# A change to a kernel

A Trainium2 kernel in Tile for eight cores. Each change is traced through the code before it is run; then its result is given, and at the end why.

## The inputs

From the reference program:

~~~python
kernel_name = 'mk_adaln_d1_jaxref_r4_6d898b'
~~~

The reference program's inputs, by name, type and shape, before any split over the cores:

~~~text
L0_attn_x: bfloat16 [2, 2048, 256]
L0_attn_qkv_w: bfloat16 [768, 256]
L0_attn_qkv_b: bfloat16 [768]
L0_attn_proj_w: bfloat16 [256, 256]
L0_attn_proj_b: bfloat16 [256]
L0_ffn_gate_w: bfloat16 [8, 256]
L0_ffn_gate_b: bfloat16 [8]
L0_ffn_expert_bias: bfloat16 [8]
L0_ffn_w1: bfloat16 [8, 256, 1024]
L0_ffn_b1: bfloat16 [8, 1024]
L0_ffn_w2: bfloat16 [8, 1024, 256]
L0_ffn_b2: bfloat16 [8, 256]
L0_c: bfloat16 [2, 256]
L0_wmod: bfloat16 [256, 1536]
~~~

## The kernel

This version passes the check below. Parts that the changes do not touch are left out, as marked.

~~~python
from collections import deque
from contextlib import ExitStack
import ml_dtypes
import numpy as np
import concourse.bass as bass
from concourse import mybir
F32 = mybir.dt.float32
BF16 = mybir.dt.bfloat16
F16 = mybir.dt.float16
I32 = mybir.dt.int32
U32 = mybir.dt.uint32
U16 = mybir.dt.uint16
ALU = mybir.AluOpType
ACT = mybir.ActivationFunctionType
AX = mybir.AxisListType
N = 2048
D = 256
H = 16
HD = 16
E = 8
DFF = 1024
NQ = 512
NB = 4
NSEL = 6
NG = E + 1
LMIN = 1e-30
OFF = 240.0
GAPMAX = 500.0
def input_shard_spec():
    return {"L0_attn_x": ("core_a", None, None), "L0_c": ("core_a", None)}
def _tables():
    pos = np.arange(N, dtype=np.float64)
    inv = 1.0 / 10000.0 ** (np.arange(0, HD, 2, dtype=np.float64) / HD)
    ang = pos[None, :] * np.repeat(inv, 2)[:, None]
    cos, sin = np.cos(ang), np.sin(ang)
    sgn = np.where(np.arange(HD) % 2 == 0, -1.0, 1.0)[:, None]
    t = np.stack([np.tile(cos, (8, 1)), np.tile(sgn * sin, (8, 1))], 1)
    return np.concatenate([t, t], 2).astype(np.float16)
def _consts():
# ... lines 40 to 52 left out
    iota = np.tile(np.arange(8, dtype=np.float32), (128, 1))
# ... lines 54 to 58 left out
    slots = np.tile(np.arange(128 * NG), (128, 1)).astype(np.float16)
    return c16, cb, c32, cl, slots
def kernel(tc, ins, outs):
# ... lines 62 to 78 left out
    with ExitStack() as es:
# ... lines 80 to 84 left out
        ps_s = es.enter_context(tc.psum_pool(name="ps_s", bufs=2))
        ps_o = es.enter_context(tc.psum_pool(name="ps_o", bufs=1))
        ps_m = es.enter_context(tc.psum_pool(name="ps_m", bufs=2))
        ps_a = es.enter_context(tc.psum_pool(name="ps_a", bufs=1))
        turn = [0]
        def mm_tile(shape, dt=F32, name="mm"):
            if turn[0] is not None:
                turn[0] += 1
                if turn[0] % 3 == 0:
                    return ps_a.tile(shape, dt, name="acc", tag="acc")
            return ps_m.tile(shape, dt, name=name, tag="mm")
        def big_tile(shape, dt=F32):
            return ps_s.tile(shape, dt, name="S", tag="S")
        xts = [(cp if i == 0 else ep).tile([128, 4, D], BF16, name="xt%d" % i, bufs=1) for i in range(4)]
        tab = ep.tile([128, 2, N], F16, name="tab", bufs=1)
        joff = (pid % 4) * 512
        def load_x(i):
            off = ((pid + i) % 4) * 512
            nc.sync.dma_start(out=xts[i][:],
                              in_=x[0, bass.ds(off, 512), :].rearrange("(t p) d -> p t d", p=128))
        def load_tab(i):
            nc.sync.dma_start(out=tab[:, :, 512 * i:512 * i + 512], in_=tab_d[:, :, bass.ds(joff + 512 * i, 512)])
        ct = cp.tile([128, 2], BF16, name="ct")
        nc.scalar.dma_start(out=ct[:], in_=c.rearrange("o (k p) -> p (o k)", p=128))
        load_x(0)
        wmA = ep.tile([128, 2, 512], BF16, name="wmA", bufs=1)
        nc.scalar.dma_start(out=wmA[:], in_=wmod[:, 0:512].rearrange("(k p) n -> p k n", p=128))
        cb = cp.tile([128, 520], BF16, name="cb")
        nc.scalar.dma_start(out=cb[:], in_=cb_d[:, :])
        c16 = cp.tile([128, 396], F16, name="c16")
        nc.scalar.dma_start(out=c16[:], in_=c16_d[:, :])
        qw = ep.tile([128, 6, D], BF16, name="qw", bufs=1)
# ... lines 117 to 119 left out
        qb = cp.tile([128, 6], BF16, name="qb")
# ... lines 121 to 129 left out
        c32 = cp.tile([128, 146], F32, name="c32")
        ident, segc, iota = c32[:, 0:128], c32[:, 128:129], c32[:, 129:137]
        slotc = c32[:, 137:146]
        cl = cp.tile([128, 256], BF16, name="cl")
        ltri, onesb = cl[:, 0:128], cl[:, 128:256]
        slots, xw, every, perms, xnb = [], [], [], [], []
        kk = cp.tile([128, 4, N], F16, name="kk")
        va = cp.tile([128, 16, H, 17], BF16, name="va")
        w1t = [cp.tile([128, 2, DFF], BF16, name="w1_%d" % e) for e in range(4)]
        w2t = [cp.tile([128, 8, D], BF16, name="w2_%d" % e) for e in range(4)]
        hz = cp.tile([128, 512], BF16, name="hz")
        phalf = cp.tile([128, 64], F32, name="phalf")
        sil = cp.tile([128, 2], F32, name="sil")
        th = cp.tile([128, 2], F32, name="th")
        sp = cp.tile([128, 2, 2], BF16, name="sp")
        def silu():
            nc.vector.tensor_scalar(out=th[:], in0=th[:], scalar1=1.0, scalar2=0.5, op0=ALU.add, op1=ALU.mult)
            nc.vector.tensor_mul(sil[:], th[:], ct[:])
            nc.vector.tensor_copy(sp[:, :, 0], sil[:])
            nc.vector.tensor_sub(sp[:, :, 1], sil[:], sp[:, :, 0])
        mcol = cp.tile([128, 4, 2], F32, name="mcol")
        def mod_cols(wm, base, at):
            mps = mm_tile([128, 2, 2, 2])
            for w in range(2):
                for oc in range(2):
                    for kc in range(2):
                        o = base + w * 256 + oc * 128
                        nc.tensor.matmul(mps[:, w, oc, :], lhsT=wm[:, kc, o:o + 128], rhs=sp[:, kc, :],
                                         start=(kc == 0), stop=(kc == 1))
            nc.vector.tensor_reduce(out=mcol[:, at:at + 2, :], in_=mps[:], axis=AX.X, op=ALU.add)
            nc.vector.tensor_scalar(out=mcol[:, at + 1, :], in0=mcol[:, at + 1, :], scalar1=1.0, scalar2=None, op0=ALU.add)
        sa, ca1, sb, cb1 = (mcol[:, i, :] for i in range(4))
        wqk = ep.tile([128, 2, 2, 2, 2, 128], F16, name="wqk", bufs=1)
        bqk = cp.tile([128, 2, 2, 2], F32, name="bqk")
        wv = ep.tile([128, 2, D], F16, name="wv", bufs=1)
        def prep_qk(w, hf):
            p_ = big_tile([128, 2, 256])
            for kc in range(2):
                nc.tensor.matmul(p_[:, kc, :], lhsT=qw[:, 2 * w + hf, kc * 128:(kc + 1) * 128], rhs=cb[:, 0:256],
                                 start=True, stop=True)
            nc.scalar.copy(out=wqk[:, :, w, hf], in_=p_[:].rearrange("p k (s f) -> p k s f", s=2))
        def prep_mm1():
            p_ = big_tile([128, 2, 2, 256])
            for w in range(2):
                for kc in range(2):
                    nc.tensor.matmul(p_[:, w, kc, :], lhsT=qw[:, 2 * w + 1, kc * 128:(kc + 1) * 128], rhs=cb[:, 0:256],
                                     start=True, stop=True)
            return p_
        def prep_copy1(p_):
            for w in range(2):
                nc.scalar.copy(out=wqk[:, :, w, 1], in_=p_[:, w].rearrange("p k (s f) -> p k s f", s=2))
        def prep_bias():
            bps = mm_tile([128, 2, 2, 2])
            for w in range(2):
                for hf in range(2):
                    for s in range(2):
                        nc.tensor.matmul(bps[:, w, hf, s:s + 1], lhsT=cb[:, s * 128:(s + 1) * 128],
                                         rhs=qb[:, 2 * w + hf: 2 * w + hf + 1], start=True, stop=True)
            nc.vector.tensor_copy(bqk[:], bps[:])
        def prep_v():
            p_ = big_tile([128, 2, 256], BF16)
            for kc in range(2):
                for rt in range(2):
                    nc.tensor.transpose(p_[:, kc, rt * 128:(rt + 1) * 128], qw[:, 4 + rt, kc * 128:(kc + 1) * 128], identb)
            nc.scalar.copy(out=wv[:], in_=p_[:])
        hT = ep.tile([128, 2, N], F16, name="hT", bufs=1)
        kpk = cp.tile([128, 2, N], F16, name="kpk")
        qpk = cp.tile([128, 2, NQ], F16, name="qpk")
        qq = cp.tile([128, NB, 4, 128], F16, name="qq")
        def ln_stats(src, n, tag):
            st = wp.tile([128, n, 6], F32, name=tag + "st")
            mv = wp.tile([128, n, 2], F32, name=tag + "mv")
            for t in range(n):
                nc.vector.bn_stats(out=st[:, t, :], in_=src[:, t, :])
            for t in range(n):
                nc.vector.bn_aggr(out=mv[:, t, :], in_=st[:, t, :])
            rs = wp.tile([128, n], F32, name=tag + "rs")
            nc.vector.tensor_scalar(out=rs[:], in0=mv[:, :, 1], scalar1=1e-5, scalar2=None, op0=ALU.add)
            nc.gpsimd.tensor_tensor(out=rs[:], in0=rs[:], in1=phalf[:, 32:32 + n], op=ALU.pow)
            return mv, rs
        lns = {}
        def do_stats(i):
            lns[i] = ln_stats(xts[i][:], 4, "a")
        def do_norm(i):
            mv, rs = lns[i]
            hn = ep.tile([128, 4, D], F16, name="hn")
            for t in range(4):
                nc.vector.tensor_scalar(out=hn[:, t, :], in0=xts[i][:, t, :], scalar1=mv[:, t, 0:1],
                                        scalar2=rs[:, t:t + 1], op0=ALU.subtract, op1=ALU.mult)
            lns[i] = []
            for kc in range(2):
                p_ = mm_tile([128, 512], F16)
                for t in range(4):
                    nc.tensor.transpose(p_[:, t * 128:(t + 1) * 128], hn[:, t, kc * 128:(kc + 1) * 128], ident16)
                lns[i].append(p_)
        def do_hT(i):
            for kc in range(2):
                nc.scalar.activation(out=hT[:, kc, 512 * i:512 * i + 512], in_=lns[i][kc][:], func=ACT.Identity,
                                     scale=ca1[:, kc:kc + 1], bias=sa[:, kc:kc + 1])
        ropes = {}
        def rope_mm(w, hf, i, big=True):
            raw = ep.tile([128, 2, 512], F16, name="raw", bufs=3)
            if big:
                p_ = big_tile([128, 2, 512])
                ps = [p_[:, s, :] for s in range(2)]
            else:
                ps = [mm_tile([128, 512])[:] for s in range(2)]
            for s in range(2):
# ... lines 238 to 243 left out
        def rope_rot(w, hf, i, dst, sq, e1=None, e2=None):
            raw = ropes[w, hf, i]
            (e1 or nc.vector).tensor_mul(sq, raw[:, 0, :], raw[:, 0, :])
            if e2 is not None:
                e2.tensor_mul(raw[:, 0, :], raw[:, 0, :], tab[:, 0, 512 * i:512 * i + 512])
                e2.tensor_mul(raw[:, 1, :], raw[:, 1, :], tab[:, 1, 512 * i:512 * i + 512])
            else:
                nc.vector.tensor_mul(raw[:], raw[:], tab[:, :, 512 * i:512 * i + 512])
            (e2 or nc.vector).tensor_add(dst, raw[:, 0, :], raw[:, 1, :])
        ksqs = {}
        def k_rot(i, hf, e1=None):
            cols = slice(512 * i, 512 * i + 512)
            ksqs[i] = ep.tile([128, 512], BF16, name="ksq")
            rope_rot(1, hf, i, kpk[:, hf, cols], ksqs[i][:], e1)
            for gg in range(2):
                for j in range(4):
                    nc.sync.dma_start(out=kk[32 * j:32 * j + 16, 2 * hf + gg, cols],
                                      in_=kpk[64 * gg + 16 * j:64 * gg + 16 * j + 16, hf, cols])
        def k_norm(i, nps):
            ksv = ksqs[i][:].rearrange("p (i s) -> p s i", s=16)
            for s in range(16):
                nc.tensor.matmul(nps[:, 32 * i:32 * i + 32], lhsT=bnb[:, 128 - s:256 - s], rhs=ksv[:, s, :],
                                 start=(s == 0), stop=(s == 15))
        def do_q(hf):
            rope_mm(0, hf, 0)
            rope_rot(0, hf, 0, qpk[:, hf, :], qsq[:, hf, :])
        qsq = cp.tile([128, 2, NQ], BF16, name="qsq")
        def do_v(i):
            p_ = big_tile([128, 4, 256])
            for t in range(4):
                kt = 4 * i + t
                for kc in range(2):
                    nc.tensor.matmul(p_[:, t, :], lhsT=hT[:, kc, kt * 128:(kt + 1) * 128], rhs=wv[:, kc, :],
                                     start=(kc == 0), stop=(kc == 1))
            nc.scalar.copy(out=va[:, 4 * i:4 * i + 4, :, 0:16], in_=p_[:].rearrange("p t (h d) -> p t h d", h=H))
        kbds = [cp.tile([128, 8, 16 * NSEL], F16, name="kbd%d" % hf) for hf in range(2)]
        t2s = [cp.tile([128, 8], F32, name="t2_%d" % hf) for hf in range(2)]
        def sel_keys(hf, nps):
            top = wp.tile([128, 8], F32, name="top")
            tix = wp.tile([128, 8], U32, name="tix")
            nc.vector.max_with_indices(top[:], tix[:], nps[:])
            gix = wp.tile([128, NSEL], U16, name="gix")
            nc.vector.tensor_scalar(out=gix[:], in0=tix[:, 0:NSEL], scalar1=16.0, scalar2=segc, op0=ALU.mult, op1=ALU.add)
            ksel = wp.tile([128, 16 * NSEL], F16, name="ksel")
            rest = wp.tile([128, 1], F32, name="rest")
            nc.gpsimd.tensor_tensor(out=rest[:], in0=top[:, NSEL:NSEL + 1], in1=phalf[:, 0:1], op=ALU.pow)
            yield
            pick = nc.gpsimd.indirect_copy(ksel[:], kpk[:, hf, :], gix[:], i_know_this_is_slow=True)
            if hf == 1:
                tc.hold_ready_signals([list(range(8))], pick.ins)
            tcol = wp.tile([128, 128], F32, name="tcol")
            nc.vector.tensor_copy(tcol[:], rest[:].to_broadcast([128, 128]))
            t_ = mm_tile([128, 8, 16])
            nc.tensor.matmul(t_[:], lhsT=tcol[:], rhs=ident, start=True, stop=True)
            nc.vector.tensor_reduce(out=t2s[hf][:], in_=t_[:], axis=AX.X, op=ALU.max)
            yield
# ... lines 300 to 303 left out
        def spread_q(qbd, g, src):
            nc.vector.tensor_mul(qbd[:, g], src.unsqueeze(1).to_broadcast([128, 4, 128]),
                                 m4.unsqueeze(2).to_broadcast([128, 4, 128]))
        qbds = {0: wp.tile([128, 4, 4, 128], F16, name="qbd")}
        def next_q(b):
            qbds[b] = wp.tile([128, 4, 4, 128], F16, name="qbd")
            for g in range(4):
                spread_q(qbds[b], g, qq[:, b, g, :])
                yield
        def shift_rows(hf, b0, nb):
            q_ = mm_tile([128, nb, 8])
            for t in range(nb):
                nc.tensor.matmul(q_[:, t, :], lhsT=qsq[:, hf, (b0 + t) * 128:(b0 + t + 1) * 128], rhs=blkb,
                                 start=True, stop=True)
            z = zall[:, b0:b0 + nb, 8 * hf:8 * hf + 8]
            qn = wp.tile([128, nb, 8], F32, name="qn%d" % nb)
            qf = qn[:].rearrange("p t h -> p (t h)")
            nc.vector.tensor_scalar(out=qn[:], in0=q_[:], scalar1=1e-6, scalar2=None, op0=ALU.add)
            if hf == 0 and nb == 1:
                nc.gpsimd.tensor_tensor(out=qf, in0=qf, in1=phalf[:, 0:8 * nb], op=ALU.pow)
            else:
                y = wp.tile([128, 8 * nb], F32, name="ny%d" % nb)
                t_ = wp.tile([128, 8 * nb], F32, name="nt%d" % nb)
# ... lines 327 to 339 left out
            for t in range(nb):
                b = b0 + t
                for u in range(2):
                    hs = slice(4 * u, 4 * u + 4)
                    s_ = mm_tile([128, 4, 16 * NSEL])
                    nc.tensor.matmul(s_[:], lhsT=qpk[:, hf, b * 128:(b + 1) * 128], rhs=kbds[hf][:, hs, :],
                                     start=True, stop=True)
                    nc.vector.tensor_reduce(out=smax[:, t, hs], in_=s_[:], axis=AX.X, op=ALU.max)
                    if b == 0 and hf == 0 and u == 0:
                        heat(2)
                    nc.vector.scalar_tensor_tensor(out=z[:, t, hs], in0=z[:, t, hs], scalar=1.02, in1=smax[:, t, hs],
                                                   op0=ALU.mult, op1=ALU.max)
# ... lines 352 to 354 left out
                    nc.tensor.matmul(p_[:], lhsT=sel16[:, u, :], rhs=qpk[:, hf, b * 128:(b + 1) * 128],
                                     start=True, stop=False)
                    nc.tensor.matmul(p_[:], lhsT=zsp[:, b, 2 * hf + u, :], rhs=ident16, start=False, stop=True)
                    if b == 0:
                        spread_q(qbds[0], 2 * hf + u, p_[:])
                    else:
                        nc.vector.tensor_copy(qq[:, b, 2 * hf + u, :], p_[:])
                    yield
        zall = cp.tile([128, NB, H], F32, name="zall")
        sall = cp.tile([128, NB, H], F32, name="sall")
        zsp = cp.tile([128, NB, 4, 128], F16, name="zsp")
        def heat(n, p_=None):
            p_ = mm_tile([128, 512], name="heat")[:] if p_ is None else p_[:, 0, :]
            for _ in range(n):
                nc.tensor.matmul(p_, lhsT=hz[:, 0:128], rhs=hz[:], start=True, stop=True)
        def shifts(hf, nps, g2):
            for _ in sel_keys(hf, nps):
                yield
            yield from g2
        n0 = ps_o.tile([128, 128], F32, name="po", tag="po")
        with tc.manual_schedule(engines={mybir.EngineType.DVE, mybir.EngineType.Activation, mybir.EngineType.PE,
# ... lines 376 to 379 left out
            for g in range(4):
                (nc.gpsimd if g < 2 else nc.vector).memset(kk[:, g, :], 0.0)
            nc.gpsimd.memset(zsp[:], 0.0)
            nc.scalar.activation(out=th[:], in_=ct[:], func=ACT.Tanh, scale=0.5)
            heat(12)
            do_stats(0)
            silu()
            prep_qk(1, 0)
            prep_qk(0, 0)
            mod_cols(wmA, 0, 0)
            heat(3)
            do_norm(0)
            do_hT(0)
# ... lines 393 to 434 left out
            rope_mm(1, 1, 1)
            heat(1)
            next(sk)
            next(g2)
            nc.gpsimd.memset(va[:, :, :, 16:17], 1.0)
            wmB = cp.tile([128, 2, 1024], BF16, name="wmB")
            nc.gpsimd.dma_start(out=wmB[:], in_=wmod[:, 512:1536].rearrange("(k p) n -> p k n", p=128))
            pw = cp.tile([128, 2, D], BF16, name="pw")
            nc.gpsimd.dma_start(out=pw[:], in_=proj_w.rearrange("(t p) d -> p t d", p=128))
            pb = cp.tile([128, D], BF16, name="pb")
            nc.gpsimd.dma_start(out=pb[:], in_=proj_b[:].unsqueeze(0).to_broadcast([128, D]))
            gw = cp.tile([8, D], BF16, name="gw")
            nc.gpsimd.dma_start(out=gw[:], in_=gate_w[:, :])
            gb8 = cp.tile([128, 2, 8], BF16, name="gb8")
            nc.gpsimd.dma_start(out=gb8[:, 0, :], in_=gate_b[:].unsqueeze(0).to_broadcast([128, 8]))
            nc.gpsimd.dma_start(out=gb8[:, 1, :], in_=ebias[:].unsqueeze(0).to_broadcast([128, 8]))
            b1r = cp.tile([64, 128], BF16, name="b1r")
            nc.gpsimd.dma_start(out=b1r[:], in_=b1.rearrange("e (f p) -> (e f) p", p=128))
            b2s = cp.tile([8, D], BF16, name="b2s")
            nc.gpsimd.dma_start(out=b2s[:], in_=b2[:, :])
            nc.gpsimd.dma_start(out=cl[:], in_=cl_d[:, :])
            for _ in g2:
                pass
            rope_rot(0, 1, 0, qpk[:, 1, :], qsq[:, 1, :])
            for i in range(2):
                k_rot(i, 1)
                k_norm(i, n1)
            spb = wp.tile([128, 2, 2, 128], BF16, name="spb", bufs=1)
            nc.vector.tensor_copy(spb[:], sp[:].unsqueeze(3).to_broadcast([128, 2, 2, 128]))
            bvb = wp.tile([128, 2, 128], F16, name="bvb", bufs=1)
            nc.vector.tensor_copy(bvb[:], qb[:, 4:6].unsqueeze(2).to_broadcast([128, 2, 128]))
        def more_keys():
            for i in range(2, 4):
                rope_mm(1, 1, i, False)
                yield
                k_rot(i, 1)
# ... lines 471 to 474 left out
            w1t.extend(lp.tile([128, 2, DFF], BF16, name="w1_%d" % e) for e in range(4, E))
            w2t.extend(lp.tile([128, 8, D], BF16, name="w2_%d" % e) for e in range(4, E))
            xw.append(lp.tile([128, 2, DFF], BF16, name="xw1"))
            xw.append(lp.tile([128, 8, D], BF16, name="xw2"))
            every.append(lp.tile([128, 8, 2 * D + 2], BF16, name="every"))
            slots.append(lp.tile([128, 128 * NG], F16, name="slots"))
            perms.extend(lp.tile([128, 128 * (NG if b % 2 else E)], F16, name="perm%d" % b) for b in range(NB))
            xnb.extend(lp.tile([128, D], F16, name="xnb%d" % b) for b in range(NB))
        last_exp = [None]
        def qk_exp(b, g, k2):
            S = big_tile([128, 2, 4, 128])
            for t in range(2):
                kt = 2 * k2 + t
                nc.tensor.matmul(S[:, t, :, :], lhsT=kk[:, g, kt * 128:(kt + 1) * 128], rhs=qbds[b][:, g],
                                 start=True, stop=True)
            P = pp.tile([128, 2, 4, 128], BF16, name="P")
            last_exp[0] = nc.scalar.activation(out=P[:], in_=S[:], func=ACT.Exp, scale=0.25)
            return P
        def pv(po, P, b, g, k2):
            for t in range(2):
                kt = 2 * k2 + t
                for j in range(4):
                    h = 4 * g + j
                    nc.tensor.matmul(po[:, h, :], lhsT=P[:, t, j, :], rhs=va[:, kt, h, :],
                                     start=(h == 0 and kt == 0), stop=(h == H - 1 and kt == 15), skip_group_check=True)
        gab = cp.tile([128, 2, D], F32, name="gab")
        ga, gb = gab[:, 0, :], gab[:, 1, :]
        wpj = cp.tile([128, 2, D], F16, name="wpj")
        gpb = cp.tile([128, D], F32, name="gpb")
        gwT = cp.tile([128, 2, 8], F32, name="gwT")
        gbias = cp.tile([128, 8], F32, name="gbias")
        ngsum = cp.tile([128, 8], F32, name="ngsum")
        b1T = cp.tile([128, 64], F32, name="b1T")
        b1b = cp.tile([128, 64], BF16, name="b1b")
        nb1 = cp.tile([128, 64], F32, name="nb1")
        cfull = cp.tile([8, D], F16, name="cfull")
        chalf = cp.tile([8, D], F16, name="chalf")
        def gate_row(w, o):
            gps = mm_tile([128, D])
            for i, (kc, hl) in enumerate(((0, 0), (0, 1), (1, 0), (1, 1))):
                nc.tensor.matmul(gps[:], lhsT=spb[:, kc, hl, :], rhs=wmB[:, kc, o:o + 256], start=(i == 0), stop=(i == 3))
            sg = wp.tile([128, D], F32, name="sg", bufs=1)
            nc.vector.tensor_scalar(out=sg[:], in0=gps[:], scalar1=0.0, scalar2=-0.5, op0=ALU.is_ge, op1=ALU.add)
            nc.vector.scalar_tensor_tensor(out=gab[:, w, :], in0=sg[:], scalar=4.0, in1=gps[:], op0=ALU.mult, op1=ALU.mult)
            yield
            nc.vector.scalar_tensor_tensor(out=gab[:, w, :], in0=gab[:, w, :], scalar=0.5, in1=sg[:],
                                           op0=ALU.max, op1=ALU.mult)
            yield
        def late_consts():
            mod_cols(wmB, 256, 2)
            yield from gate_row(0, 0)
            for kc in range(2):
                p_ = mm_tile([128, 256], BF16)
                for rt in range(2):
                    nc.tensor.transpose(p_[:, rt * 128:(rt + 1) * 128], pw[:, rt, kc * 128:(kc + 1) * 128], identb)
                nc.vector.tensor_mul(wpj[:, kc, :], p_[:], ga)
            nc.vector.tensor_mul(gpb[:], ga, pb[:])
            yield
            p_ = mm_tile([128, 256])
            for kc in range(2):
                nc.tensor.matmul(p_[:], lhsT=bvb[:, kc, :], rhs=wpj[:, kc, :], start=(kc == 0), stop=(kc == 1))
            nc.vector.tensor_add(gpb[:], gpb[:], p_[:])
            yield
            p_ = mm_tile([128, 2, 8], BF16)
            for kc in range(2):
                nc.tensor.transpose(p_[:, kc, :], gw[:, kc * 128:(kc + 1) * 128], identb[0:8, 0:8])
            nc.vector.tensor_copy(gwT[:], p_[:])
            nc.vector.tensor_add(gbias[:], gb8[:, 0, :], gb8[:, 1, :])
            sbb = wp.tile([128, 2, 128], F32, name="sbb", bufs=1)
            nc.vector.tensor_copy(sbb[:], sb[:].unsqueeze(2).to_broadcast([128, 2, 128]))
            none = wp.tile([128, 128], F32, name="none", bufs=1)
            nc.vector.memset(none[:], -1.0)
            p_ = mm_tile([128, 2, 8])
            for kc in range(2):
                nc.tensor.matmul(p_[:, 0, :], lhsT=sbb[:, kc, :], rhs=gwT[:, kc, :], start=(kc == 0), stop=(kc == 1))
            nc.vector.tensor_add(gbias[:], gbias[:], p_[:, 0, :])
            nc.vector.tensor_mul(gwT[:], gwT[:], cb1[:].unsqueeze(2).to_broadcast([128, 2, 8]))
            for kc in range(2):
                nc.tensor.matmul(p_[:, 1, :], lhsT=none[:], rhs=gwT[:, kc, :], start=(kc == 0), stop=(kc == 1))
            nc.vector.tensor_copy(ngsum[:], p_[:, 1, :])
            yield
        def ffn_consts():
            yield from gate_row(1, 768)
            p_ = mm_tile([128, 64], BF16)
            nc.tensor.transpose(p_[:], b1r[:], identb[0:64, 0:64])
            nc.vector.tensor_copy(b1T[:], p_[:])
            nc.vector.tensor_scalar(out=nb1[:], in0=b1T[:], scalar1=-1.0, scalar2=None, op0=ALU.mult)
            nc.vector.tensor_copy(b1b[:], p_[:])
            yield
            p_ = mm_tile([128, 2, 2, 8])
            for e in range(E):
                for k in range(2):
                    for a in range(2):
                        for f in range(4):
                            i = 4 * a + f
                            nc.tensor.matmul(p_[:, k, a, e:e + 1], lhsT=w2t[e][:, i, 128 * k:128 * k + 128],
                                             rhs=b1b[:, 8 * e + i:8 * e + i + 1], start=(f == 0), stop=(f == 3))
                    yield
            ch = wp.tile([128, 2, 2, 8], F32, name="ch", bufs=1)
            nc.vector.tensor_copy(ch[:], p_[:])
            nc.vector.tensor_add(ch[:, :, 1, :], ch[:, :, 0, :], ch[:, :, 1, :])
            t_ = mm_tile([8, 2, 2, 128])
            for a in range(2):
                for k in range(2):
                    nc.tensor.transpose(t_[:, a, k, :], ch[:, k, a, :], ident)
            for dst, a in ((chalf, 0), (cfull, 1)):
                cs = wp.tile([8, D], F32, name="cs")
                nc.vector.tensor_add(cs[:], t_[:, a].rearrange("p k d -> p (k d)"), b2s[:])
                nc.vector.tensor_mul(dst[:], cs[:], gab[0:8, 1, :])
            yield
        state = [dict() for _ in range(NB)]
        masks = [cp.tile([128, 8], BF16, name="mask%d" % b) for b in range(NB)]
        mTs = [cp.tile([8, 128], F16, name="mT%d" % b) for b in range(NB)]
        keyrow = [cp.tile([128, 2, 128], F16, name="keyrow%d" % p) for p in range(NB // 2)]
        xnb1 = cp.tile([128, 8], F32, name="xnb1")
        xb1 = cp.tile([128, 8], F32, name="xb1")
        def post(b, po):
            st = state[b]
            l = wp.tile([128, H], F32, name="l")
            nc.vector.tensor_scalar(out=l[:], in0=po[:, :, 16], scalar1=LMIN, scalar2=None, op0=ALU.max)
            nc.vector.reciprocal(l[:], l[:])
            o_sb = wp.tile([128, H, 16], F16, name="o_sb")
            nc.vector.tensor_mul(o_sb[:], po[:, :, 0:16], l[:].unsqueeze(2).to_broadcast([128, H, 16]))
            xpb = wp.tile([128, D], F32, name="xpb", bufs=1)
            nc.gpsimd.tensor_add(xpb[:], xts[0][:, b, :], gpb[:])
            yield
            p_ = mm_tile([128, 2, 128], F16)
            of = o_sb[:].rearrange("p h d -> p (h d)")
            for kc in range(2):
                nc.tensor.transpose(p_[:, kc, :], of[:, kc * 128:(kc + 1) * 128], ident16)
            oT = wp.tile([128, 2, 128], F16, name="oT")
            nc.vector.tensor_copy(oT[:], p_[:])
            yield
            q_ = mm_tile([128, 256])
            for kc in range(2):
                nc.tensor.matmul(q_[:], lhsT=oT[:, kc, :], rhs=wpj[:, kc, :], start=(kc == 0), stop=(kc == 1))
            x1 = wp.tile([128, 1, D], F32, name="x1", bufs=4)
            nc.vector.tensor_add(x1[:, 0, :], q_[:], xpb[:])
            st["x1"] = x1
            yield
            p_ = mm_tile([128, 2, 128])
            for kc in range(2):
                nc.tensor.transpose(p_[:, kc, :], x1[:, 0, kc * 128:(kc + 1) * 128], ident)
            mv, rs = ln_stats(x1[:], 1, "b")
            xT = wp.tile([128, 2, 128], F32, name="xT", bufs=1)
            if b == NB - 1:
                nc.scalar.copy(out=xT[:], in_=p_[:])
            else:
                nc.vector.tensor_copy(xT[:], p_[:])
            yield
            l_ = mm_tile([128, 8])
            for kc in range(2):
                nc.tensor.matmul(l_[:], lhsT=xT[:, kc, :], rhs=gwT[:, kc, :], start=(kc == 0), stop=(kc == 1))
            lg = wp.tile([128, 8], F32, name="lg")
            nc.vector.scalar_tensor_tensor(out=lg[:], in0=ngsum[:], scalar=mv[:, 0, 0:1], in1=l_[:], op0=ALU.mult, op1=ALU.add)
            nc.vector.scalar_tensor_tensor(out=lg[:], in0=lg[:], scalar=rs[:, 0:1], in1=gbias[:], op0=ALU.mult, op1=ALU.add)
            mx = wp.tile([128, 8], F32, name="mx")
            ix = wp.tile([128, 8], U32, name="ix")
            nc.vector.max_with_indices(mx[:], ix[:], lg[:])
            ixf = wp.tile([128, 1], F32, name="ixf")
# ... lines 635 to 638 left out
            r_ = mm_tile([128, 8])
            nc.tensor.matmul(r_[:], lhsT=ltri, rhs=mask[:], start=True, stop=not odd)
            if odd:
                nc.tensor.matmul(r_[:], lhsT=onesb, rhs=masks[b - 1][:], start=False, stop=True)
            nc.vector.tensor_scalar(out=xnb[b][:], in0=x1[:, 0, :], scalar1=mv[:, 0, 0:1], scalar2=rs[:, 0:1],
                                    op0=ALU.subtract, op1=ALU.mult)
            yield
            rm = wp.tile([128, 8], F32, name="rm")
            nc.vector.tensor_mul(rm[:], r_[:], mask[:])
            r = wp.tile([128, 1], F32, name="r")
            nc.vector.tensor_reduce(out=r[:], in_=rm[:], axis=AX.X, op=ALU.add)
            key = wp.tile([128, 1], F32, name="key")
            nc.vector.scalar_tensor_tensor(out=key[:], in0=ixf[:], scalar=128.0, in1=r[:], op0=ALU.mult, op1=ALU.add)
            if odd:
                more = wp.tile([128, 1], F32, name="more")
                nc.vector.tensor_scalar(out=more[:], in0=r[:], scalar1=128.0, scalar2=None, op0=ALU.is_ge)
                jump = wp.tile([128, 1], F32, name="jump")
                nc.vector.tensor_scalar(out=jump[:], in0=ixf[:], scalar1=-128.0, scalar2=128.0 * (E - 1),
                                        op0=ALU.mult, op1=ALU.add)
                nc.vector.scalar_tensor_tensor(out=key[:], in0=jump[:], scalar=more[:, 0:1], in1=key[:],
                                               op0=ALU.mult, op1=ALU.add)
            kb = wp.tile([128, 128], F16, name="kb")
            nc.vector.tensor_scalar(out=perms[b][:, 0:384], in0=slots[0][:, 0:384], scalar1=key[:, 0:1], scalar2=None,
                                    op0=ALU.is_equal)
            w = perms[b].shape[1]
            nc.vector.tensor_scalar(out=perms[b][:, 384:w], in0=slots[0][:, 384:w], scalar1=key[:, 0:1], scalar2=None,
                                    op0=ALU.is_equal)
            st["perm"] = True
            yield
            nc.vector.tensor_copy(kb[:], key[:].to_broadcast([128, 128]))
            kb_ = mm_tile([128, 128])
            nc.tensor.matmul(kb_[:], lhsT=kb[:], rhs=ident16, start=True, stop=True)
            nc.vector.tensor_copy(keyrow[b // 2][:, odd, :], kb_[:])
            m_ = mm_tile([8, 128], BF16)
            nc.tensor.transpose(m_[:], mask[:], identb)
            nc.vector.tensor_copy(mTs[b][:], m_[:])
            yield
            if odd:
                om = wp.tile([128, 8], BF16, name="om")
                nc.vector.tensor_scalar(out=om[:], in0=mask[:], scalar1=more[:, 0:1], scalar2=None, op0=ALU.mult)
                o_ = mm_tile([128, 8])
                nc.tensor.matmul(o_[:], lhsT=onesb, rhs=om[:], start=True, stop=True)
                oh = wp.tile([128, 8], F32, name="oh")
                nc.vector.tensor_scalar(out=oh[:], in0=o_[:], scalar1=0.0, scalar2=None, op0=ALU.is_gt)
                oi = wp.tile([1, 8], F32, name="oi")
                nc.vector.tensor_mul(oi[:], oh[0:1, :], iota[0:1, :])
                ei = wp.tile([1, 1], I32, name="ei")
                nc.vector.tensor_reduce(out=ei[:], in_=oi[:], axis=AX.X, op=ALU.max)
                ev = nc.values_load(ei[:], engines={mybir.EngineType.SP}, min_val=0, max_val=E - 1)
                nc.sync.dma_start(out=xw[0][:], in_=w1[bass.ds(ev, 1)].rearrange("o (k p) f -> p (o k) f", p=128))
                nc.sync.dma_start(out=xw[1][:], in_=w2[bass.ds(ev, 1)].rearrange("o (k p) f -> p (o k) f", p=128))
                bx = wp.tile([128, 8, 8], F32, name="bx", bufs=1)
                nc.vector.tensor_mul(bx[:], nb1[:].rearrange("p (e i) -> p i e", e=E),
                                     oh[:].unsqueeze(1).to_broadcast([128, 8, 8]))
                nc.vector.tensor_reduce(out=xnb1[:], in_=bx[:], axis=AX.X, op=ALU.add)
                nc.vector.tensor_scalar(out=xb1[:], in0=xnb1[:], scalar1=-1.0, scalar2=None, op0=ALU.mult)
                yield
        flag, drained = [], []
        def ffn(p, redo=False):
            blocks = (2 * p, 2 * p + 1)
            last = p == NB // 2 - 1
            turn[0] = None
            accs = []
            hgs, pts, h1s, ys = {}, {}, {}, {}
            def gather(g):
                p_ = mm_tile([128, 2, 128])
                use = blocks if g < E else blocks[1:]
                for kc in range(2):
                    for b in use:
                        nc.tensor.matmul(p_[:, kc, :], lhsT=xnb[b][:, kc * 128:(kc + 1) * 128],
                                         rhs=perms[b][:, 128 * g:128 * g + 128], start=(b == use[0]), stop=(b == use[-1]))
                hgs[g] = wp.tile([128, 2, 128], BF16, name="hg")
                for kc in range(2):
                    if last and kc or drained and not last:
                        nc.scalar.activation(out=hgs[g][:, kc, :], in_=p_[:, kc, :], func=ACT.Identity,
                                             scale=cb1[:, kc:kc + 1], bias=sb[:, kc:kc + 1])
                    else:
                        nc.vector.tensor_scalar(out=hgs[g][:, kc, :], in0=p_[:, kc, :], scalar1=cb1[:, kc:kc + 1],
                                                scalar2=sb[:, kc:kc + 1], op0=ALU.mult, op1=ALU.add)
            def scatter(g):
                y, pt = ys.pop(g), pts.pop(g)
                if g == order[0]:
                    accs.append(ps_a.tile([128, 2, D], F32, name="acc", tag="acc"))
                acc = accs[0]
                if g == order[0]:
                    for h, b in enumerate(blocks):
                        nc.tensor.matmul(acc[:, h, :], lhsT=mTs[b][:], rhs=(chalf if last else cfull)[:], start=(h == 0),
                                         stop=False, skip_group_check=True)
                for h in range(2):
                    if g < E or h:
                        nc.tensor.matmul(acc[:, h, :], lhsT=pt[:, h, :], rhs=y[:], start=False, stop=(g == order[-1]),
                                         skip_group_check=True)
            def up(g):
                w, nb, pb_ = (w1t[g], nb1[:, 8 * g:8 * g + 8], b1T[:, 8 * g:8 * g + 8]) if g < E else (xw[0], xnb1[:], xb1[:])
                if last:
                    h1 = pp.tile([128, 2, 4, 128], BF16, name="P")[:].rearrange("p a f n -> p (a f) n")
                else:
                    h1 = wp.tile([128, 8, 128], BF16, name="h1", bufs=2)[:]
                h1s[g] = h1
                if last:
                    pb2 = big_tile([128, 2, 4, 128])
                for a in range(2):
                    p_ = pb2[:, a] if last else mm_tile([128, 4, 128])[:]
                    for f in range(4):
                        for kc in range(2):
                            fo = (4 * a + f) * 128
                            nc.tensor.matmul(p_[:, f, :], lhsT=w[:, kc, fo:fo + 128], rhs=hgs[g][:, kc, :],
                                             start=(kc == 0), stop=(kc == 1))
                    if a == 1 and last:
                        for f in range(4):
                            nc.scalar.activation(out=h1[:, 4 + f, :], in_=p_[:, f, :], func=ACT.Relu,
                                                 bias=pb_[:, 4 + f:5 + f])
                    else:
                        nc.vector.tensor_tensor(out=h1[:, 4 * a:4 * a + 4, :], in0=p_[:],
                                                in1=nb[:, 4 * a:4 * a + 4].unsqueeze(2).to_broadcast([128, 4, 128]),
                                                op=ALU.max)
                    yield
            def down(g):
                w = w2t[g] if g < E else xw[1]
                h1 = h1s.pop(g)
                p_ = mm_tile([128, 256])
                for f in range(8):
                    nc.tensor.matmul(p_[:], lhsT=h1[:, f, :], rhs=w[:, f, :], start=(f == 0), stop=(f == 7))
                    if f == 3:
                        yield
                pts[g] = wp.tile([128, 2, 128], F16, name="pt", bufs=3)
                nc.vector.tensor_scalar(out=pts[g][:], in0=keyrow[p][:], scalar1=slotc[:, g:g + 1], scalar2=None,
                                        op0=ALU.is_equal)
                ys[g] = wp.tile([128, D], F16, name="ysb")
                nc.vector.tensor_mul(ys[g][:], p_[:], gb)
                yield
            order = [0, 1, 2, 3, 4, E, 5, 6, 7]
            gather(order[0])
            yield
            for n in range(NG + 1):
                if n == 5 and last and not redo:
                    flag.append(any_flag())
                if n < NG:
                    if n + 1 < NG:
                        gather(order[n + 1])
                    yield from up(order[n])
                else:
                    state[blocks[0]]["up"] = True
                if n > 1:
                    scatter(order[n - 2])
                if n > 0:
                    yield from down(order[n - 1])
            scatter(order[NG - 1])
            acc = accs[0]
            w = 2 * D + (0 if last or redo else 2)
            res = wp.tile([128, 2 * D + 2], BF16, name="res", bufs=1)
            if w > 2 * D:
                gap = wp.tile([128, NB, H], F32, name="gap", bufs=1)
                nc.gpsimd.tensor_sub(gap[:], zall[:], sall[:])
                gmax = wp.tile([128, 1], F32, name="gmax", bufs=1)
                nc.vector.tensor_reduce(out=gmax[:], in_=gap[:], axis=AX.XY, op=ALU.max)
                nc.vector.tensor_scalar(out=res[:, 2 * D:w], in0=gmax[:].to_broadcast([128, 2]), scalar1=GAPMAX,
                                        scalar2=None, op0=ALU.is_gt)
            for h, b in enumerate(blocks):
                nc.vector.tensor_add(res[:, D * h:D * h + D], acc[:, h, :], state[b]["x1"][:, 0, :])
            yield
            ea = every[0][:, :, 0:w]
# ... lines 801 to 804 left out
            ov = out.rearrange("a (r q p) d -> q p (a r) d", r=4, q=NB, p=128)
            for h, b in enumerate(blocks):
                for hf in range(2):
                    (nc.scalar if hf and last else nc.sync).dma_start(
                        out=ov[b, :, 4 * hf:4 * hf + 4, :], in_=every[0][:, 4 * hf:4 * hf + 4, D * h:D * h + D])
            yield
        def any_flag():
            fl = wp.tile([128, 1], F32, name="fl", bufs=1)
            nc.vector.tensor_reduce(out=fl[:], in_=every[0][:, :, 2 * D:2 * D + 1], axis=AX.XY, op=ALU.max)
            f_ = mm_tile([1, 128])
            nc.tensor.transpose(f_[:], fl[:], ident)
            fm = wp.tile([1, 1], F32, name="fm", bufs=1)
            nc.vector.tensor_reduce(out=fm[:], in_=f_[:], axis=AX.X, op=ALU.max)
            fi = wp.tile([1, 1], I32, name="fi", bufs=1)
            nc.vector.tensor_copy(fi[:], fm[:])
            return nc.values_load(fi[:], min_val=0, max_val=1)
        def exact_rows(b):
            qbds[b] = wp.tile([128, 4, 4, 128], F16, name="qbd")
            for g in range(4):
                hf, u = g // 2, g % 2
                for ex in range(2):
                    p_ = mm_tile([128, 128])
                    nc.tensor.matmul(p_[:], lhsT=sel16[:, u, :], rhs=qpk[:, hf, b * 128:(b + 1) * 128],
                                     start=True, stop=not ex)
                    if ex:
                        nc.tensor.matmul(p_[:], lhsT=zsp[:, b, g, :], rhs=ident16, start=False, stop=True)
                    spread_q(qbds[b], g, p_[:])
                    if ex:
                        break
                    mrow = wp.tile([128, 4, 4], F32, name="mrow")
                    for j in range(4):
                        for kc in range(4):
                            s_ = mm_tile([128, 512])
                            nc.tensor.matmul(s_[:], lhsT=qbds[b][:, g, j, :], rhs=kk[:, g, 512 * kc:512 * kc + 512],
                                             start=True, stop=True)
                            nc.vector.tensor_reduce(out=mrow[:, j, kc:kc + 1], in_=s_[:], axis=AX.X, op=ALU.max)
                    mmax = wp.tile([128, 4], F32, name="mmax")
                    nc.vector.tensor_reduce(out=mmax[:], in_=mrow[:], axis=AX.X, op=ALU.max)
                    nc.vector.tensor_scalar(out=zsp[:, b, g, 16:128:32], in0=mmax[:], scalar1=-1.0 / 64, scalar2=None,
                                            op0=ALU.mult)
        fast, slow = deque(), deque()
        def step(q):
            while q and (q is fast or ready()):
                try:
                    next(q[0])
                    return
                except StopIteration:
                    q.popleft()
                    if q is slow:
                        slow_b.popleft()
        slow_b = deque()
        def ready():
            b = slow_b[0]
            return b < 0 or "perm" in state[b]
        def setup_fill():
            yield from more_keys()
            g2 = shift_rows(1, 0, 1)
            sk = sel_keys(1, n1)
            with tc.high_priority():
                next(sk)
                next(sk)
            yield
            next(g2)
            yield
            lc = late_consts()
            for _ in range(4):
                yield next(lc)
            with tc.high_priority():
                next(sk)
            yield
            yield from g2
            yield from block_q(1)
            yield from lc
        def block_q(b):
            yield from shift_rows(0, b, 1)
            yield from shift_rows(1, b, 1)
            yield from next_q(b)
        fast.append(setup_fill())
        units = [(b, g, k2) for b in range(NB) for g in range(4) for k2 in range(8)]
        wloads = deque((e, w) for w in (1, 0) for e in range(E))
        pend = deque()
        pos = {}
        def finish_unit():
            P, u = pend.popleft()
            b, g, k2 = u
            if (g, k2) == (0, 0):
                pos[b] = ps_o.tile([128, H, 17], F32, name="po", tag="po")
            pv(pos[b], P, *u)
            if (g, k2) == (3, 7):
                fast.append(post(b, pos[b]))
                if b % 2:
                    slow.append(ffn(b // 2))
                    slow_b.append(b)
        for i, u in enumerate(units):
            if u[1:] == (1, 2) and 0 < u[0] < NB - 1:
                fast.append(block_q(u[0] + 1))
            P = qk_exp(*u)
            if i % 2 == 1 and wloads:
                e, w = wloads.popleft()
                dst = (w2t if w else w1t)[e]
                dma = nc.sync.dma_start(out=dst[:], in_=(w2 if w else w1)[e].rearrange("(k p) f -> p k f", p=128))
                tc.add_manual_dep(dma.ins, last_exp[0].ins.name,
                                  mybir.DependencyInfo(mybir.DependencyClass.Sync, mybir.DependencyReason.DATA), reason="pace")
            if i == 20:
                nc.sync.dma_start(out=slots[0][:], in_=slots_d[:, :])
            if i == 42:
                slow.append(ffn_consts())
                slow_b.append(-1)
            pend.append((P, u))
            if len(pend) > 2:
                finish_unit()
                step(fast)
                if u[0] == 0:
                    step(fast)
                if slow and ready() and (i < 64 or 6 * i % 15 < 6):
                    step(slow)
        drained.append(True)
        while pend:
            step(slow)
            finish_unit()
        first, second = slow
        def more(q):
            return next(q, StopIteration) is not StopIteration
        while fast:
            with tc.high_priority():
                if "perm" in state[NB - 1]:
                    more(second)
                step(fast)
            for n in range(2):
                if "up" not in state[0]:
                    more(first)
                if not n:
                    heat(1, big_tile([128, 2, 512]))
        while "up" not in state[0]:
            more(first)
        going = True
        while more(second):
            going = going and more(first)
        with tc.If(flag[0] != 0, preferred_fallthrough_block=False):
            for b in range(NB):
                exact_rows(b)
                po = ps_o.tile([128, H, 17], F32, name="po", tag="po")
                for g in range(4):
                    for k2 in range(8):
                        pv(po, qk_exp(b, g, k2), b, g, k2)
                for _ in post(b, po):
                    pass
                if b % 2:
                    for _ in ffn(b // 2, True):
                        pass
~~~

## The check

Each version is built for the chip and then run in the instruction-level simulator with its race detector on. The run must end, and the outputs must be finite and agree with the reference within bounds. A version can fail by a data race, a semaphore race, a deadlock, NaN or inf, wrong values, a read of memory that it has not written, or a refusal by the build. The simulator fills memory that was never written with NaN and refuses most reads of bytes that still belong to an earlier tile. Tile gives a tile its slot at its first write; tiles of one tag take their slots in the order in which the code first writes them, while other ready work may be reordered; a deadlock over slots is found when the kernel is built. The race detector takes semaphore waits and drains, with what follows from them, as order. Queue order serves between TensorE's matmuls and transposes, except in the row-tile case below; on another engine it does not order a compute instruction's write after an earlier compute instruction's read, whatever the distance. It also counts as data races, when nothing orders them, two engines on one PSUM bank and 32-partition quadrant, reads included; two matmuls from different row tiles of one tiling mode into one bank and quadrant; and two Pool instructions in which different Q7 cores both read or both write the same 16 partitions, the cores being counted from each operand's start partition. A wait on an engine's compute instruction covers its earlier compute instructions. Most reads of SBUF or PSUM bytes last written under another tensor's name are refused, padding included.

## Change 1, to the kernel above

~~~diff
--- before.py
+++ after.py
@@ -553,7 +553,7 @@
                 nc.tensor.matmul(p_[:, 1, :], lhsT=none[:], rhs=gwT[:, kc, :], start=(kc == 0), stop=(kc == 1))
             nc.vector.tensor_copy(ngsum[:], p_[:, 1, :])
             yield
-        def ffn_consts():
+        def ffn_rows():
             yield from gate_row(1, 768)
             p_ = mm_tile([128, 64], BF16)
             nc.tensor.transpose(p_[:], b1r[:], identb[0:64, 0:64])
@@ -561,7 +561,8 @@
             nc.vector.tensor_scalar(out=nb1[:], in0=b1T[:], scalar1=-1.0, scalar2=None, op0=ALU.mult)
             nc.vector.tensor_copy(b1b[:], p_[:])
             yield
-            p_ = mm_tile([128, 2, 2, 8])
+        def ffn_consts():
+            p_ = ps_o.tile([128, 2, 2, 8], F32, name="po", tag="po")
             for e in range(E):
                 for k in range(2):
                     for a in range(2):
@@ -720,14 +721,14 @@
                 if g == order[0]:
                     accs.append(ps_a.tile([128, 2, D], F32, name="acc", tag="acc"))
                 acc = accs[0]
-                if g == order[0]:
-                    for h, b in enumerate(blocks):
-                        nc.tensor.matmul(acc[:, h, :], lhsT=mTs[b][:], rhs=(chalf if last else cfull)[:], start=(h == 0),
-                                         stop=False, skip_group_check=True)
                 for h in range(2):
                     if g < E or h:
-                        nc.tensor.matmul(acc[:, h, :], lhsT=pt[:, h, :], rhs=y[:], start=False, stop=(g == order[-1]),
-                                         skip_group_check=True)
+                        nc.tensor.matmul(acc[:, h, :], lhsT=pt[:, h, :], rhs=y[:], start=(g == order[0] and h == 0),
+                                         stop=False, skip_group_check=True)
+                if g == order[-1]:
+                    for h, b in enumerate(blocks):
+                        nc.tensor.matmul(acc[:, h, :], lhsT=mTs[b][:], rhs=(chalf if last else cfull)[:], start=False,
+                                         stop=False, skip_group_check=True)
             def up(g):
                 w, nb, pb_ = (w1t[g], nb1[:, 8 * g:8 * g + 8], b1T[:, 8 * g:8 * g + 8]) if g < E else (xw[0], xnb1[:], xb1[:])
                 if last:
@@ -908,7 +909,7 @@
             if i == 20:
                 nc.sync.dma_start(out=slots[0][:], in_=slots_d[:, :])
             if i == 42:
-                slow.append(ffn_consts())
+                slow.append(ffn_rows())
                 slow_b.append(-1)
             pend.append((P, u))
             if len(pend) > 2:
@@ -923,6 +924,7 @@
             step(slow)
             finish_unit()
         first, second = slow
+        consts = ffn_consts()
         def more(q):
             return next(q, StopIteration) is not StopIteration
         while fast:
@@ -933,10 +935,12 @@
             for n in range(2):
                 if "up" not in state[0]:
                     more(first)
-                if not n:
-                    heat(1, big_tile([128, 2, 512]))
+                more(consts)
+                heat(1, big_tile([128, 2, 512]))
         while "up" not in state[0]:
             more(first)
+        while more(consts):
+            pass
         going = True
         while more(second):
             going = going and more(first)
~~~

### Trace

**Step 1. The hunks in order.**
- `ffn_consts` is split. `ffn_rows` keeps `gate_row(1, 768)`, `b1T`, `nb1` and `b1b`.
- The new `ffn_consts` keeps the `chalf`/`cfull` work. Its long-lived `p_` moves from `mm_tile` to `ps_o`, tag `po`, one slot.
- `scatter`: the `mTs` matmuls move from the first group to the last. `start` goes to the first `pt` matmul with h = 0, and every `stop` becomes False.
- At i == 42 `ffn_rows()` is queued. `consts = ffn_consts()` is made after the drain loop.
- In the `while fast` loop, `more(consts)` and a `heat` run twice per trip. `while more(consts)` follows before the last loop.

Partly left out and not guessed at: `post` (four lines before `r_`), `shift_rows`, `more_keys`, `ffn` (the collective), `_consts`, `rope_mm`, `sel_keys`.

**Step 2. Does the accumulation in `acc` still give the same sum?** `acc` is [128, 2, 256] F32, 2048 bytes, one bank. First trip: g = 0, h = 0 has `start=(g == order[0] and h == 0)` True and M = 128. The Trainium skill's page on PSUM says this clears the bits of the whole bank in the quadrants written, so columns 0-255 are overwritten and 256-511 have clear bits. Then g = 0, h = 1 has start False and overwrites there.

Middle trip: g = E is order[5], and `if g < E or h` gives h = 1 only, an add. Last trip: g = 7 adds both halves, then the two `mTs` matmuls add onto set bits. No second start occurs, so the sum has the same terms in another order. All operands on these matmuls are F16 from SBUF.

**Step 3. Does the missing `stop` matter?** The reader is `nc.vector.tensor_add(res[...], acc[:, h, :], ...)`. The skill's PSUM page states that `last_mm` behaves as no flag and that a synchronised read in mid-group is allowed. The matmuls carry `skip_group_check=True`. A builder check beyond that cannot be seen; this stays a small doubt.

**Step 4. Row tiles in that bank.** The `mTs` operands have K = 8 from partition 0, and the `pt` operands have K = 128. The two K = 8 matmuls share one row tile, so no pair comes from different row tiles of one mode. Queue order serves.

**Step 5. Is `cfull` written before `scatter(order[-1])` in `ffn(0)`?** Count calls of `ffn(0)`: 1 for the first gather, 2 for n = 0, then 4 for each n = 1..8, giving 35 yields. Call 36 sets `state[...]["up"]` and stops in the middle of `down`; call 37 ends `down`; call 38 issues the last scatter.

Before the drain, `ffn(0)` is appended at i = 65 and stepped only when 6·i mod 15 < 6, that is i mod 5 in {0, 3}. From 65 to 127 that is 26 steps at most, plus 2 in the drain: 28. The `while fast` loop and the loop after it stop at 36 through `if "up" not in state[0]`. Calls 37 and 38 come only in `while more(second)`, after `while more(consts)` has written both rows. `ffn(1)`'s last scatter is later still. Closed by that loop order.

**Step 6. `first, second = slow`.** `ffn_rows` has three yields, so from i = 42 it ends near 45, before `ffn(0)` enters. With `slow` empty, `if slow and ready()` skips. At the end two generators remain. `nb1`, `b1T` and `gab[:, 1]` are still written before `up`, `bx` and `down` read them.

**Step 7. Can the `po` slot deadlock?** `pos[3]` owns the only slot until `post(3)` reads it in its first step (`l`, `o_sb`). The new `p_` is first written by `more(consts)` in the first trip, after `step(fast)`. The question is whether `post(3)` heads `fast`. `post(2)` joins at i = 97 and needs about nine steps, with 31 steps of `fast` left, and `block_q(3)` joined at 74. The printed yields leave ample room, though `shift_rows` is partly hidden. So `post(3)` is alone, its two DVE reads come first, and the PE waits on work that needs nothing later. The next user of `po` is under `tc.If`, after `nc.vector.tensor_copy(ch[:], p_[:])`.

**Step 8. Can the two `mm` slots deadlock at `t_`?** Sixteen yields come from the e, k loops, so call 17 allocates `t_`: trip 9, n = 0. `down` in `first` may hold one slot over a yield, since call 36 leaves its `p_` open. `post` holds `r_` over one yield near its fifth step, long before trip 9; its printed late steps hold none. `second` has had at most three calls, two gathers and `up` on big tiles, so it has not reached `down`. One slot is thus free, and `t_` is read by both `cs` adds before the yield. If the hidden lines add a yield, trip 9 is the `odd` step, whose `o_` is also consumed inside it.

**Step 9. Does the changed `turn` count hurt before `ffn(0)` sets it to None?** Two fewer `mm_tile` calls move later tiles among `acc` and `mm`. A tile once held over sixteen yields is gone, so pressure falls. `r_` is read in the next step of the only active fast generator. `ffn(0)` first writes `acc` at its call 10, many fast steps later.

**Step 10. The groups in the new `p_`.** Each column runs f = 0..3 with `start=(f == 0)` and completes before the next start; cleared bits leave data in place. Every column of k, a, e is written before `ch` reads: 2·2·8 = 32. The shape is 128 bytes of the bank.

**Step 11. The second `heat`.** It writes a fresh `S` tile that nobody reads; the slots turn on PE order and on exps or FFN reads already issued. `hz` is unchanged. PSUM stays at 4 + 1 + 2 + 1 = 8 banks.

**Step 12. Weighing.** Nothing certain was found. The riskiest new access is the late read of `cfull` in `ffn(0)`'s last scatter, closed by `while more(consts)` standing before `while more(second)`. The remaining doubts are the absent `stop` and hidden yields affecting slots. The forecast is a pass.

Verdict before the run: it passes the check (chance of passing: 83 in 100).

### Result

The version passed the check.

## Why change 1 passed

A near version read memory that it had not written, or went out of bounds:

~~~text
concourse.bass_interp.WorkerFailure: Worker process crashed during simulation: 1 (exit code 1), 2 (exit code 1), 3 (exit code 1), 4 (exit code 1), 5 (exit code 1), 6 (exit code 1), 7 (exit code 1), 8 (exit code 1)
Worker 1 raised RuntimeError: Attempt to read data for sbuf tensor cfull_733 (id: 106) accessed memory that's uninitialized
(The other workers' errors are in this exception's `raised`, and on stderr.)
~~~

From that version to this one:

~~~diff
--- before.py
+++ after.py
@@ -726,5 +726,5 @@
                         nc.tensor.matmul(acc[:, h, :], lhsT=pt[:, h, :], rhs=y[:], start=(g == order[0] and h == 0),
                                          stop=False, skip_group_check=True)
-                if g == order[-2]:
+                if g == order[-1]:
                     for h, b in enumerate(blocks):
                         nc.tensor.matmul(acc[:, h, :], lhsT=mTs[b][:], rhs=(chalf if last else cfull)[:], start=False,
~~~

The easiest place to break is the read of `cfull` in `scatter`, because `ffn_consts` now finishes late. The rule comes from the code and the near version's message: `cfull` must be written, in the order the code issues, before the matmul that reads it.

`ffn(0)` has 35 yields before its trip n = 9. Call 36 sets `state[blocks[0]]["up"]`, then runs `scatter(order[n - 2])`, that is order[7] or `order[-2]`, and stops inside `down`. The loop `while "up" not in state[0]` forces call 36 at the latest, and it stands before `while more(consts)`.

With `if g == order[-2]` the `mTs` matmuls, reading `cfull` because `last` is False for `ffn(0)`, are therefore issued while the writes to `cfull` may still be unissued. The near version reported "sbuf tensor cfull_733 ... uninitialized"; the message names no instruction, but the `mTs` matmul is the only printed reader of `cfull`, and the one line that differs moves just that read.

With `if g == order[-1]` they wait for `scatter(order[NG - 1])` after the loop, in call 38. Calls 37 and 38 come only from `going = going and more(first)`, which follows `while more(consts)`. Both rows are written by then. The reordered sum in `acc` keeps one start on the bank, and the Trainium skill's PSUM page has later matmuls overwrite where bits are clear and add where set.

On a chip. No chip run of this version is shown, and a pass in the simulator leaves that open.

The trace in hindsight. Step 5 decided it, and its call numbers 36, 37 and 38 hold; the near version's failure confirms how little separates call 36 from call 38. One bound there is one too high: "26 steps at most" should be 25, since 65 to 127 holds 13 values with i mod 5 = 0 and 12 with i mod 5 = 3; "28" should then be 27. Both stay under 36, so the closing line stands. The pass settles for this build the doubt of step 3 about the absent `stop`, and the slot doubts of steps 7 and 8, which leaned on left-out lines in `post` and `shift_rows`.

To carry over. When a producer is split off into a generator finished later, count the consumer generator's calls up to the read, and check that the loop which exhausts the producer stands before the call that issues it; one group earlier can be enough to fail.
